# A change to a kernel

A Trainium2 kernel in raw Bass. Each change is traced through the code before it is run; then its result is given, and at the end why.

## The inputs

From the reference program:

~~~python
kernel_name = 'mk_prb_d2_jaxref_r8_c8ced8'
~~~

The reference program's inputs, by name, type and shape:

~~~text
L0_attn_x: float32 [2, 512, 256]
L0_attn_Wq: float32 [256, 128]
L0_attn_Wk: float32 [256, 128]
L0_attn_Wkg1: float32 [256, 16]
L0_attn_Wkg2: float32 [16, 128]
L0_attn_bkg2: float32 [128]
L0_attn_Wv: float32 [256, 256]
L0_attn_Wg: float32 [256, 256]
L0_attn_bg: float32 [256]
L0_attn_Wo: float32 [256, 256]
L0_attn_ln1_w: float32 [256]
L0_attn_ln2_w: float32 [256]
L0_attn_W1: float32 [256, 704]
L0_attn_W3: float32 [256, 704]
L0_attn_W2: float32 [704, 256]
L0_ffn_w_gate_up: float32 [2048, 256]
L0_ffn_w_proj: float32 [256, 1024]
L1_attn_w_qkv: float32 [256, 768]
L1_attn_b_qkv: float32 [768]
L1_attn_w_out: float32 [256, 256]
L1_attn_b_out: float32 [256]
L1_ffn_Wq: float32 [256, 256]
L1_ffn_Wk: float32 [256, 256]
L1_ffn_Wv: float32 [256, 256]
L1_ffn_Wo: float32 [256, 256]
L1_ffn_w_ln1: float32 [256]
L1_ffn_w_ln2: float32 [256]
L1_ffn_Wr: float32 [8, 256]
L1_ffn_Wg: float32 [8, 512, 256]
L1_ffn_Wu: float32 [8, 512, 256]
L1_ffn_Wd: float32 [8, 256, 512]
~~~

## The kernel

This version passes the check below. Parts that the changes do not touch are left out, as marked.

~~~python
import math
import numpy as np
import concourse.bass as bass
from concourse import mybir
from concourse.alu_op_type import AluOpType as ALU
F32 = mybir.dt.float32
F32R = mybir.dt.float32r
BF16 = mybir.dt.bfloat16
I32 = mybir.dt.int32
U32 = mybir.dt.uint32
ACT = mybir.ActivationFunctionType
AX = mybir.AxisListType
P = 128
D = 256
KC = D // P
CH = 512
NC = 2
TPC = CH // P
NT = NC * TPC
H = 16
HD = D // H
KD = 8
# ... lines 23 to 25 left out
SWH = sum(SW)
# ... lines 27 to 49 left out
CONST = [("ident", P), ("sel", 8 * P), ("selt", 15 * H), ("rope", TPC * 8), ("iota", 8), ("one", 2), ("mask", P)]
# ... lines 51 to 53 left out
    def tick(self, key):
        self.n += 1
        known = self.order.setdefault(key, self.n)
        assert known == self.n, (key, known, self.n)
        return self.sem, 1
    def upto(self, key):
        return self.sem, self.order.get(key, 1)
def build(nc, orders, w_pack, t_pack, c_pack, vec_pack, bias_pack, x_in, out):
    from contextlib import ExitStack
    ctx = ExitStack()
    with ctx:
# ... lines 65 to 82 left out
        ident = sb("ident", [P], F32)
# ... lines 84 to 86 left out
        maskf = sb("maskf", [P], F32)
        identb = sb("identb", [P], BF16)
        maskb = sb("maskb", [P], BF16)
        vec = sb("vec", [16], F32)
        bias = sb("bias", [1280], F32)
        X = sb("X", [NT, D], F32)
        XN = sb("XN", [NT, D], F32)
        XA = sb("XA", [NT, D], F32)
        XTh = sb("XTh", [KC, NC * CH], F32R)
        XTl = sb("XTl", [KC, NC * CH], F32R)
        x1_at = cursor[0]
        X1h = sb("X1h", [KC, NC * CH], F32R)
        X1l = sb("X1l", [KC, NC * CH], F32R)
# ... lines 100 to 103 left out
        hm = sb("hm", [3, CH], F32)
# ... lines 105 to 124 left out
        m1, _ = plan([("w1h", [2, SWH], F32R), ("w1l", [2, SWH], F32R), ("w3h", [2, SWH], F32R),
# ... lines 126 to 128 left out
        m3, _ = plan([("w2h", [6, D], F32R), ("w2l", [6, D], F32R)], qka_at)
# ... lines 130 to 140 left out
        L0 = {**r0, **m0, **m1, **m2, **m3, **m4, **m5, **m6}
# ... lines 142 to 146 left out
        qkv_w, _ = plan([("qkv0h", [2 * 768], F32R), ("qkv0l", [2 * 768], F32R), ("qkv1h", [2 * 768], F32R),
# ... lines 148 to 151 left out
        l1a, _ = plan([("P3", [2, 3, 4, CH], BF16)], o)
        l1c, o2 = plan([("qkt", [3, CH], F32), ("rr", [2, CH], F32), ("rt", [2, 32, 4], F32)], mlp_at)
        wo_w, _ = plan([("wo0h", [512], F32R), ("wo0l", [512], F32R), ("wo1h", [512], F32R), ("wo1l", [512], F32R),
                        ("wrh", [256], F32R), ("wrl", [256], F32R)], x1_at)
        pta, _ = plan([("PTa", [4, 1280], F32)], mlp_at)
        ew = []
        for s in range(2):
            q, _ = plan([(f"{w}{s}_{x}", [1024], F32R) for w in ("eg", "eu", "ed") for x in "hl"], slot_at[s])
            ew.append(q)
        L1 = {**l1, **l1a, **l1b, **l1c, **pta}
        CONSTS = 16 * (len(CONST) + 2)
        Wh, Wl = {}, {}
# ... lines 164 to 174 left out
        def flat(t):
            a = t[:]
            return a if len(a.shape) == 2 else a.rearrange("p a b -> p (a b)")
        def wv(t, n):
            return flat(t).rearrange("p (k n) -> p k n", n=n)
        banks = [ctx.enter_context(nc.psum_tensor(f"bank{i}", [P, CH], F32)) for i in range(8)]
        pieces = nc.dram_tensor("pieces", [4, 3, 512, CH], BF16).ap()
        s_const = sem("constants_loaded")
        s_x = [sem("x0_loaded"), sem("x1_loaded")]
        s_stg = [sem(f"stage{i}_loaded") for i in range(NSTG)]
# ... lines 185 to 192 left out
        mm = tally("products_done")
# ... lines 194 to 196 left out
        lo = tally("low_parts")
        proj = tally("projection_copied")
        dproj = tally("projection_taken")
        decay = tally("decay_ready")
        sgl = tally("silu_g_ready")
# ... lines 202 to 238 left out
        setup = tally("constants_cast")
# ... lines 240 to 250 left out
            return [s for s in range(len(steps)) if steps[s][0] == u]
        FF = [s for c in range(NC) for s in steps_of(("ff", c))]
        SWS = [s for c in range(NC) for s in steps_of(("sw", c))]
        MOE = [s for u in units if u[0] not in ("ff", "sw") for s in steps_of(u)]
        LAG = 2
# ... lines 256 to 267 stand in the diff
            if 0 <= i - 2 < N_GLA:
                ORDER.append(("read", i - 2))
            if last_in is not None:
                ORDER.append(("hm", last_in))
                last_in = None
            if i < N_GLA:
                ORDER.append(("rep", i))
            if i in ff_slot:
                last_in = ff_slot[i]
                ORDER.append(("in", last_in))
            if 0 <= i - 3 < N_GLA:
                ORDER.append(("red", i - 3))
            if i in ff_slot and last_in >= LAG:
                ORDER.append(("out", last_in - LAG))
                if (last_in - LAG) % FF_STEPS == FF_STEPS - 1:
                    ORDER.append(("ss", (last_in - LAG) // FF_STEPS))
# ... lines 284 to 292 stand in the diff
                [("wo", 1, 0), ("wo", 1, 1)], [("rms", 1, 0)], [("xat", 1, 0), ("xat", 1, 1)],
                [("swout", 0)], [("ln", 0, 0)], [("ln", 0, 1)], [("l1", 0, "xt", 0), ("l1", 0, "xt", 1)],
                [("l1", 0, "x1", 0), ("l1", 0, "x1", 1)]]
        for i, s in enumerate(SWS):
            ORDER += [("in", s), ("hm", s)]
            if i >= LAG:
                ORDER.append(("out", s - LAG))
# ... lines 300 to 323 left out
        after = {}
# ... lines 325 to 386 left out
        def stack(sp, n, h0=0, h1=H):
            for j in range(6):
                for dst, row, part in ((stacks[n % 2][0], 0, PIECE_Q[j]), (stacks[n % 2][1], 256, PIECE_K[j])):
                    src = pieces[n, part, row + HD * h0:row + HD * h1, :].rearrange("(h r) t -> r h t", r=HD)
                    sp.dma_start(dst[HD * j:HD * (j + 1), h0:h1, :], src).then_inc(s_stack[n % 2][h0 // 8], 16)
        @block.sync
        def _(sp):
            sp.dma_start(X[:, 0:TPC, :], x_in[0].rearrange("(t p) d -> p t d", p=P)).then_inc(s_x[0], 16)
            o = 0
            for (name, n), t in zip(CONST, (ident, L0["wf"], L0["selt"], rope, iota8, one, maskf)):
                src = c_pack[:, o:o + n]
                dst = flat(t)[:, 0:n]
                sp.dma_start(dst, src).then_inc(s_const, 16)
                o += n
            sp.dma_start(vec[:], vec_pack).then_inc(s_const, 16)
            sp.dma_start(bias[:], bias_pack).then_inc(s_const, 16)
            sp.dma_start(X[:, TPC:NT, :], x_in[1].rearrange("(t p) d -> p t d", p=P)).then_inc(s_x[1], 16)
            def load(j):
                if j >= NSTG:
                    sp.wait_ge(*w_split.upto(j - NSTG))
                _n, _c, m, src = JOBS[j]
                sp.dma_start(stg[:, j % NSTG, 0:m], w_pack[:, src:src + m]).then_inc(s_stg[j % NSTG], 16)
# ... lines 409 to 411 left out
            sp.wait_ge(*setup.upto("sel"))
            for i, p in enumerate(PIECES):
                if i >= 2:
                    sp.wait_ge(*t_abs.upto((PIECES[i - 2], 0)))
                sp.dma_start(L0["wf"][:, i % 2, :], t_pack[:, p * CH:(p + 1) * CH]).then_inc(s_wf[i % 2], 16)
            for j in range(n0, LAST_JOB["qkv1"] + 1):
                load(j)
            for n in range(4):
                sp.wait_ge(*p_l.upto(4 * n + 3))
                for pc in range(3):
                    sp.dma_start(pieces[n, pc].rearrange("(b r) t -> r b t", r=P), L1["P3"][:, n % 2, pc]).then_inc(s_pw, 16)
                if n == 0:
                    sp.wait_ge(s_pw, 48)
                    stack(sp, 0)
            sp.wait_ge(s_pw, 4 * 48)
            sp.wait_ge(*mm.upto(("v", N_TILES // 2 - 1)))
# ... lines 428 to 430 left out
            for n in (2, 3):
                for half in range(2):
                    sp.wait_ge(*mm.upto(("st", H * (n - 2) + 8 * half + 7, 2)))
# ... lines 434 to 436 left out
            for c in range(NC):
                for t in range(TPC):
                    sp.wait_ge(*ydone.upto(((("moe", NE - 1), c), t)))
                sp.dma_start(out[c].rearrange("(t p) d -> p t d", p=P), X[:, c * TPC:(c + 1) * TPC, :]).then_inc(s_out, 16)
            sp.wait_ge(s_out, 32)
        @block.tensor
        def _(pe):
            held = {}
            def claim(b, who, key):
                if b in held:
                    pe.wait_ge(*held[b][0].upto(held[b][1]))
                held[b] = (who, key)
# ... lines 449 to 452 left out
            def product(outap, terms, start=True, stop=True, **kw):
                n = len(terms)
                for i, (a, b_) in enumerate(terms):
                    last = nc.tensor.matmul(outap, a, b_, start=start and i == 0, stop=stop and i == n - 1, **kw)
                return last
            def feature(b, w, n, col, M, xh, xl, c):
                h_, l_ = wv(Wh[w], n), wv(Wl[w], n)
                cs = slice(c * CH, (c + 1) * CH)
                terms = []
                for k in range(KC):
                    terms += [(h_[:, k, col:col + M], xh[:, k, cs]), (h_[:, k, col:col + M], xl[:, k, cs]),
                              (l_[:, k, col:col + M], xh[:, k, cs])]
                return product(banks[b][0:M, :], terms)
            def token(outap, w, n, col, N, xh, xl, t, **kw):
                h_, l_ = wv(Wh[w], n), wv(Wl[w], n)
                ts = slice(t * P, (t + 1) * P)
                terms = []
                for k in range(KC):
                    terms += [(xh[:, k, ts], h_[:, k, col:col + N]), (xh[:, k, ts], l_[:, k, col:col + N]),
                              (xl[:, k, ts], h_[:, k, col:col + N])]
                return product(outap, terms, **kw)
# ... lines 474 to 480 stand in the diff
                    for k in range(KC):
                        b = c * 4 + (v == "x1") * 2 + k
# ... lines 483 to 489 stand in the diff
                        ("kg1", P, 0, lo, ("kg", 0, c)), ("q", P, 0, proj, ("q", c)), ("k", P, 0, dproj, ("k", c)),
                        ("v", D, 0, lo, ("v", 0, c, 0)), ("v", D, P, lo, ("v", 0, c, 1))]):
# ... lines 492 to 510 stand in the diff
                    last = nc.tensor.transpose(bb[:, q * P:(q + 1) * P], L0["wq"][:, PIECES.index(p) % 2, q * P:(q + 1) * P],
                                               identb[:])
                last.then_inc(*mm.tick(("tern", p)))
            def mlp_in(s, gb, ub):
                (kind, c), m, n = steps[s]
                for b, gate, who in ((gb, True, sgr), (ub, False, hmr)):
                    claim(b, who, s)
                    key = ("gate" if gate else "up", s)
                    cs = slice(c * CH, (c + 1) * CH)
                    if kind == "ff":
# ... lines 521 to 523 left out
                        terms = [(L0["wgu"][:, k, col:col + P], x[:, k, cs]) for k in range(KC) for x in (XTh, XTl)]
                        product(banks[b][:], terms).then_inc(*mm.tick(key))
                    elif kind == "sw":
                        feature(b, "w1" if gate else "w3", SWH, SWO[m], SW[m], X1h, X1l, c).then_inc(*mm.tick(key))
                    else:
                        feature(b, f"{'eg' if gate else 'eu'}{kind[1]}", EI, m * P, P, XTh, XTl, c).then_inc(*mm.tick(key))
            def mlp_out(s, yb):
# ... lines 531 to 537 left out
                M = SW[m] if kind == "sw" else P
# ... lines 539 to 572 left out
            def replicate(i):
                c, d = i // H, i % H
                if d == 0:
                    for h2 in range(2):
                        pe.wait_ge(*lo.upto(("v", 0, c, h2)))
                claim(d % 2, ug, i)
                cs = slice(c * CH, (c + 1) * CH)
                product(banks[d % 2][:], [(L0["sel"][:, d % 8, :], L0["VTh"][:, d // 8, cs]),
                                          (L0["sel"][:, d % 8, :], L0["VTl"][:, d // 8, cs])]).then_inc(*mm.tick(("rep", i)))
# ... lines 582 to 598 left out
            def qk_project(u):
# ... lines 600 to 602 left out
                if u % TPC == 0:
                    for k in range(KC):
                        pe.wait_ge(*lo.upto((("xt", "x1")[a], 1, c, k)))
# ... lines 606 to 662 left out
            def attend(q, j):
                n = q // 4
                c, a = n // 2, n % 2
                if j == 0:
# ... lines 667 to 672 left out
                    claim(6, o_sb, q)
# ... lines 674 to 678 left out
                                            pt[:, hh, PT_AT[j]:PT_AT[j] + w], start=j == 0, stop=j == 3,
                                            skip_group_check=True)
                if j == 3:
                    last.then_inc(*pv.tick(q))
            def attend_rows(q):
# ... lines 684 to 693 stand in the diff
                elif op == "tern2":
                    to_products(it[1])
                elif op == "in":
                    if it[1] in SWS and steps[it[1]][1] == 0:
                        c = steps[it[1]][0][1]
                        for k in range(KC):
                            pe.wait_ge(*lo.upto(("xat", 0, c, k)))
                        for w in ("w1", "w3"):
                            wait_w(w)
                    if it[1] in MOE and steps[it[1]][1] == 0:
                        (_, e), c = steps[it[1]][0]
                        for k in range(KC):
                            pe.wait_ge(*lo.upto(("mt", 1, c, k)))
# ... lines 707 to 721 left out
                elif op == "wo":
                    _, c, pr = it
                    wait_w("o")
                    for k in range(KC):
                        pe.wait_ge(*lo.upto(("got", 0, c, k)))
# ... lines 727 to 731 left out
                elif op == "l1":
                    _, c, v, k = it
# ... lines 734 to 753 left out
                elif op == "at":
                    _, n, k = it
                    pe.wait_ge(*tok.upto(("att", 4 * n + 3)))
                    claim(7, lo, ("at", n, k))
                    transposes(7, lambda t: XA[:, n // 2 * TPC + t, k * P:(k + 1) * P]).then_inc(*mm.tick(("at", n, k)))
                elif op == "wout":
                    _, n, pr = it
                    c, a = n // 2, n % 2
                    for k in range(KC):
                        pe.wait_ge(*lo.upto(("at", n, k)))
# ... lines 764 to 768 left out
                elif op == "mt":
                    _, c, k = it
# ... lines 771 to 773 left out
                elif op == "lg":
                    c = it[1]
                    for k in range(KC):
                        pe.wait_ge(*lo.upto(("mt", 1, c, k)))
                    wait_w("wr")
                    claim(7, proj, ("lg", c))
                    feature(7, "wr", P, 0, P, XTh, XTl, c).then_inc(*mm.tick(("lg", c)))
                elif op == "lgt":
                    c = it[1]
                    pe.wait_ge(*proj.upto(("lg", c)))
                    claim(7, dproj, ("lgt", c))
                    transposes(7, lambda t: L1["lgT"][:, t * P:(t + 1) * P]).then_inc(*mm.tick(("lgt", c)))
        @block.scalar
        def _(act):
            def link(ins):
                ins.then_inc(*act_chain.tick(act_chain.n))
                act.wait_ge(*act_chain.upto(act_chain.n - 1))
            def high(dst, b, key, scale=None, M=P):
                act.wait_ge(*mm.upto(key))
                src = banks[b][0:M, :]
                if scale is None:
                    ins = nc.scalar.copy(dst, src)
                else:
# ... lines 797 to 809 stand in the diff
                high(L0["KGh"][:], 0, ("kg", 0, c))
                act.wait_ge(*mm.upto(("q", c)))
# ... lines 812 to 829 stand in the diff
                if i < 8:
                    dst = L0["wgu"][:, :, 2 * i * P:(2 * i + 2) * P].rearrange("p k (r n) -> p r k n", n=P)
                    src = src.rearrange("p (r k n) -> p r k n", r=2, k=2)
                else:
# ... lines 834 to 837 left out
            def absolute(p):
                i = PIECES.index(p)
                act.wait_ge(s_wf[i % 2], 16 * (i // 2 + 1))
                if i >= 1:
                    act.wait_ge(*t_done.upto(PIECES[i - 1]))
                link(nc.scalar.copy(L0["wb"][:], L0["wf"][:, i % 2, :]))
                nc.scalar.activation(L0["ab"][:], L0["wb"][:], ACT.Abs).then_inc(*t_abs.tick((p, 0)))
                if i >= 2:
                    act.wait_ge(*t_sgn.upto(PIECES[i - 2]))
                nc.scalar.activation(L0["sgn"][:, i % 2, :], L0["wb"][:], ACT.Sign).then_inc(*t_abs.tick((p, 1)))
                act.wait_ge(*t_abs.upto((p, 1)))
            def mlp_gate(s, gb):
                (kind, c), m, n = steps[s]
                M = SW[m] if kind == "sw" else P
# ... lines 852 to 854 left out
                nc.scalar.activation(sg[0:M, s % 2, :], banks[gb][0:M, :], ACT.Silu).then_inc(*sgr.tick(s))
            def mlp_high(s):
                (kind, c), m, n = steps[s]
                M = SW[m] if kind == "sw" else P
# ... lines 859 to 861 left out
                nc.scalar.copy(ah[0:M, s % 3, :], hm[0:M, s % 3, :]).then_inc(*ahr.tick(s))
                if kind == "ff":
                    if s >= 1:
                        act.wait_ge(*(accr if s - 1 < FF_STEPS else accr2).upto(s - 1))
                    nc.scalar.activation(L0["sq"][:, 0, :], hm[:, s % 3, :], ACT.Square).then_inc(*sqr.tick(s))
# ... lines 867 to 875 left out
            def qk_scaled(u):
# ... lines 877 to 881 left out
                nc.scalar.copy(L1["qkt"][:, u % 3, D:2 * D], banks[u % 2][:, D:2 * D]).then_inc(*qk_act.tick(("qkt", u)))
            def exps(g):
# ... lines 884 to 889 left out
                        act.wait_ge(s_pw, 4 * 48)
                pt = L1["PTa" if q % 2 == 0 else "PTb"]
                for i_, (b, lo_, w) in enumerate(((3, 0, 512), (4, 512, 512), (5, 1024, 256))):
                    act.wait_ge(*mm.upto(("st", g, i_)))
# ... lines 894 to 900 stand in the diff
                elif op == "in":
                    mlp_gate(it[1], mlp_banks(it[1])[0])
                elif op == "hm":
                    mlp_high(it[1])
                elif op == "ot":
                    _, c, half = it
                    act.wait_ge(*red.upto(c * H + 8 * half + 7))
# ... lines 908 to 910 left out
                elif op == "gn" and it[2] == 0:
                    act.wait_ge(*tok.upto(("cen", it[1])))
                    nc.scalar.activation(flat(L0["otok"]), flat(L0["cen"]), ACT.Square).then_inc(*g_sq.tick(it[1]))
                elif op in ("got", "xat"):
                    _, c, k = it
                    high(X1h[:, k, c * CH:(c + 1) * CH], spare(c, k), (op, 0, c, k),
                         scale=None if op == "got" else vec[:, 2 + k:3 + k])
                elif op == "l1":
                    _, c, v, k = it
                    cs = slice(c * CH, (c + 1) * CH)
# ... lines 921 to 950 left out
                elif op == "at":
                    _, n, k = it
                    high(XTh[:, k, n // 2 * CH:(n // 2 + 1) * CH], 7, ("at", n, k))
                elif op == "mt":
                    _, c, k = it
                    high(XTh[:, k, c * CH:(c + 1) * CH], 7, ("mt", 1, c, k), scale=vec[:, 6 + k:7 + k])
                elif op == "lg":
                    act.wait_ge(*mm.upto(("lg", it[1])))
                    nc.scalar.copy(L1["lgT"][:], banks[7][:]).then_inc(*proj.tick(("lg", it[1])))
                elif op == "lgt":
                    act.wait_ge(*dproj.upto(("gap", it[1])))
                    nc.scalar.activation(small[:, 11, 0:TPC], small[:, 10, 0:TPC], ACT.Exp).then_inc(*gate_e.tick(it[1]))
        @block.vector
        def _(dve):
# ... lines 965 to 968 left out
            def link(ins):
                tell(ins)
                told()
# ... lines 972 to 986 left out
            def norm_stats(layer, c):
                stats(X, c)
                v, r1, vv, r2 = (small[:, i, 0:TPC] for i in range(4))
                link(nc.vector.tensor_scalar(v, mv[:, :, 1], EPS, None, ALU.add))
                rsqrt(r1, v, TPC, 4)
                link(nc.vector.tensor_tensor(vv, r1, r1, ALU.mult))
                link(nc.vector.tensor_tensor(vv, vv, mv[:, :, 1], ALU.mult))
                link(nc.vector.tensor_scalar(vv, vv, EPS, None, ALU.add))
                rsqrt(r2, vv, TPC, 4)
                link(nc.vector.tensor_tensor(r2, r2, r1, ALU.mult))
            def norm_rows(layer, c):
                r1, r2 = small[:, 1, 0:TPC], small[:, 3, 0:TPC]
                for t in range(TPC):
                    g = c * TPC + t
                    nc.vector.tensor_scalar(XN[:, g, :], X[:, g, :], mv[:, t, 0:1], r1[:, t:t + 1], ALU.subtract,
                                            ALU.mult).then_inc(*dve_chain.tick(dve_chain.n))
                    nc.vector.tensor_scalar(XA[:, g, :], X[:, g, :], mv[:, t, 0:1], r2[:, t:t + 1], ALU.subtract,
                                            ALU.mult).then_inc(*xn_ready.tick((layer, c, t)))
                dve.wait_ge(*xn_ready.upto((layer, c, TPC - 1)))
            def low(dst, b, hi_t, key, scale=None):
                dve.wait_ge(*hi.upto(key))
                if scale is None:
                    ins = nc.vector.tensor_tensor(dst, banks[b][:], hi_t.bitcast(F32), ALU.subtract)
# ... lines 1010 to 1054 stand in the diff
                scl, half, thr = small[:, 5, 0:G // 2].bitcast(BF16), small[:, 7, 0:G // 2].bitcast(BF16), small[:, 6, 0:G]
                g3 = lambda t: t[:].rearrange("p (g n) -> p g n", n=64)
                spread = lambda t: t.unsqueeze(2).broadcast_to([P, G, 64])
                dve.wait_ge(*t_abs.upto((p, 0)))
                link(nc.vector.tensor_reduce(thr, g3(L0["ab"]), AX.X, ALU.add))
                link(nc.vector.tensor_scalar(scl, thr, 1.0 / 64, 1e-8, ALU.mult, ALU.max))
                link(nc.vector.tensor_scalar(half, scl, 0.5, None, ALU.mult))
                link(nc.vector.tensor_tensor(g3(L0["ms"]), g3(L0["ab"]), spread(half), ALU.is_gt))
                link(nc.vector.tensor_tensor(g3(L0["ms"]), g3(L0["ms"]), spread(scl), ALU.mult))
                link(nc.vector.tensor_tensor(L0["dl"][:], L0["ms"][:], L0["ab"][:], ALU.subtract))
                if i >= 1:
                    dve.wait_ge(*t_sgn.upto(PIECES[i - 1]))
                nc.vector.tensor_tensor(L0["rs"][:], L0["ab"][:], L0["dl"][:], ALU.add).then_inc(*t_done.tick(p))
                dve.wait_ge(*t_done.upto(p))
            def mlp(s, ub):
                (kind, c), m, n = steps[s]
# ... lines 1071 to 1076 stand in the diff
                        dve.wait_ge(*sqr.upto(s - 3))
                nc.vector.tensor_tensor(hm[0:M, s % 3, :], sg[0:M, s % 2, :], banks[ub][0:M, :], ALU.mult).then_inc(*hmr.tick(s))
            def sum_squares(s):
                if s not in FF or steps[s][0][1] == 0 or s in squares_summed:
                    return
                squares_summed.add(s)
# ... lines 1083 to 1086 left out
                else:
                    dve.wait_ge(*accr2.upto(s - 1))
                    ins = nc.vector.tensor_tensor(L0["acc"][:, c, :], L0["acc"][:, c, :], L0["sq"][:, 0, :], ALU.add)
                ins.then_inc(*accr2.tick(s))
            squares_summed = set()
            def ff_out(c):
# ... lines 1093 to 1095 left out
                nc.vector.tensor_scalar(v, banks[4][:, 0:TPC], 1.0 / 1024, EPS_F32, ALU.mult, ALU.add).then_inc(*dproj.tick(("ss", c)))
                dve.wait_ge(*dproj.upto(("ss", c)))
                rsqrt(r, v, TPC, 4)
                for t in range(TPC):
                    g = c * TPC + t
                    nc.vector.scalar_tensor_tensor(X[:, g, :], banks[6 + t // 2][:, t % 2 * D:(t % 2 + 1) * D], r[:, t:t + 1],
                                                   X[:, g, :], ALU.mult, ALU.add).then_inc(*ydone.tick((u, t)))
# ... lines 1103 to 1110 stand in the diff
                    .then_inc(*ug.tick(i))
            def gla_scan(i):
                c = i // H
                dve.wait_ge(*ug.upto(i))
                if i >= 2:
                    dve.wait_ge(*qs.upto(i - 2))
                nc.vector.tensor_tensor_scan(L0["S"][:, i % 2, :], L0["AT"][:, c * CH:(c + 1) * CH], L0["U"][:, i % 3, :], 0.0,
                                             ALU.mult, ALU.add).then_inc(*sc.tick(i))
            def rows_in(c, pr):
                dve.wait_ge(*mm.upto(("otok", c, pr)))
                nc.vector.tensor_copy(L0["otok"][:, 2 * pr:2 * pr + 2, :].rearrange("p t d -> p (t d)"),
                                      banks[spare(c, pr)][:]).then_inc(*dproj.tick(("otok", c, pr)))
            def group_norm(c, stage):
# ... lines 1124 to 1127 left out
                if stage == 0:
                    for pr in range(2):
                        dve.wait_ge(*dproj.upto(("otok", c, pr)))
# ... lines 1131 to 1143 left out
                else:
                    link(nc.vector.tensor_tensor(nat(L0["cen"]), nat(L0["cen"]), wide(rs_), ALU.mult))
                    for pr in range(2):
                        dve.wait_ge(*sgl.upto((c, pr)))
                    nc.vector.tensor_tensor(L0["cen"][:], L0["cen"][:], XA[:, c * TPC:(c + 1) * TPC, :], ALU.mult)\
                        .then_inc(*tok.tick(("got", c)))
            def rms_rows(c, dst, key):
# ... lines 1151 to 1155 left out
                for t in range(TPC):
                    tell(nc.vector.tensor_scalar(dst[:, t, :], XA[:, c * TPC + t, :], r[:, t:t + 1], None, ALU.mult)) \
                        if t < TPC - 1 else \
                        nc.vector.tensor_scalar(dst[:, t, :], XA[:, c * TPC + t, :], r[:, t:t + 1], None, ALU.mult)\
                        .then_inc(*tok.tick((key, c)))
            def sw_out(c):
                u = ("sw", c)
                for pr in range(2):
                    dve.wait_ge(*y.upto(steps_of(u)[-1]))
                    t0 = c * TPC + 2 * pr
                    link(nc.vector.tensor_tensor(XA[:, t0:t0 + 2, :], banks[6 + pr][:].rearrange("p (t d) -> p t d", t=2),
                                                 XA[:, t0:t0 + 2, :], ALU.add))
                    for i in range(2):
# ... lines 1169 to 1175 stand in the diff
                if u >= 2:
                    dve.wait_ge(*p_l.upto(u - 2))
                nc.vector.tensor_tensor(b4(L1["rr"][:, u % 2, :]), b4(banks[4 + u % 2][:]), part3(u, 0), ALU.subtract)\
                    .then_inc(*p_r.tick(u))
            def v_rows(u):
                n, pr = u // TPC, u // 2
                a, t0 = n % 2, n // 2 * TPC + u % TPC - 1
                dve.wait_ge(*mm.upto(("v", pr)))
                dst = L1[f"Va{a}"][:, t0:t0 + 2, :, 0:HD]
                src = banks[6 + pr % 2][:].rearrange("p (t h d) -> p t h d", t=2, h=H)
                if a == 0:
                    for i in range(2):
                        ins = nc.vector.tensor_tensor(dst[:, i], src[:, i],
# ... lines 1189 to 1194 left out
            def qk_rows(u):
# ... lines 1196 to 1203 left out
                for dst, src, w in ((rt[:, 0], qv[:, :, 0:4], wide(0, 4)), (rt[:, 1, :, 0:2], qv[:, :, 2:4], wide(4, 2)),
                                    (rt[:, 1, :, 2:4], qv[:, :, 0:2], wide(6, 2))):
                    nc.vector.tensor_tensor(dst, src, w, ALU.mult).then_inc(*dve_chain.tick(dve_chain.n))
                dve.wait_ge(*dve_chain.upto(dve_chain.n - 1))
                nc.vector.tensor_tensor(qv[:, :, 0:4], rt[:, 0], rt[:, 1], ALU.add).then_inc(*tok.tick(("qkt", u)))
# ... lines 1209 to 1246 left out
            def out_rows(n, pr):
# ... lines 1248 to 1251 left out
                t0 = c * TPC + 2 * pr
                src = banks[7][:].rearrange("p (t d) -> p t d", t=2)
                dst, add = ((X, X), (XA, XN))[a]
                nc.vector.tensor_tensor(dst[:, t0:t0 + 2, :], src, add[:, t0:t0 + 2, :], ALU.add)\
                    .then_inc(*dproj.tick(("wout", n, pr)))
            def router(c):
                dve.wait_ge(*mm.upto(("lgt", c)))
                nc.vector.tensor_copy(L1["lgs"][:], banks[7][:].rearrange("p (t n) -> p t n", n=P)[:, :, 0:8])\
                    .then_inc(*dproj.tick(("lgt", c)))
                dve.wait_ge(*dproj.upto(("lgt", c)))
# ... lines 1262 to 1267 left out
                nc.vector.tensor_tensor(small[:, 10, 0:TPC], m8[:, :, 1], m8[:, :, 0], ALU.subtract).then_inc(*dproj.tick(("gap", c)))
# ... lines 1269 to 1276 left out
                for t in range(TPC):
                    tell(nc.vector.tensor_scalar(w1_[:, t], iota8[:], idx[:, t, 0:1], p1[:, t:t + 1], ALU.is_equal, ALU.mult))
                    tell(nc.vector.tensor_scalar(w2_[:, t], iota8[:], idx[:, t, 1:2], p2[:, t:t + 1], ALU.is_equal, ALU.mult))
                told()
                link(nc.vector.tensor_tensor(cw[:, c * TPC:(c + 1) * TPC, :], w1_, w2_, ALU.add))
            def moe_out(u):
                (_, e), c = u
# ... lines 1284 to 1286 left out
                    dve.wait_ge(*ydone.upto(((("moe", e - 1), c), TPC - 1)))
                for t in range(TPC):
                    g = c * TPC + t
                    nc.vector.scalar_tensor_tensor(X[:, g, :], banks[yb + t // 2][:, t % 2 * D:(t % 2 + 1) * D],
# ... lines 1291 to 1297 stand in the diff
                elif op == "tern0":
                    quantize(it[1])
                elif op == "hm":
                    mlp(it[1], mlp_banks(it[1])[1])
                    sum_squares(it[1] - 1)
                elif op == "ss":
                    sum_squares(NC * FF_STEPS - 1 if it[1] == 1 else -1)
# ... lines 1305 to 1311 left out
                elif op in ("got", "xat"):
                    _, c, k = it
                    cs = slice(c * CH, (c + 1) * CH)
                    low(X1l[:, k, cs], spare(c, k), X1h[:, k, cs], (op, 0, c, k),
                        scale=None if op == "got" else vec[:, 2 + k:3 + k])
                elif op == "wo":
                    _, c, pr = it
                    dve.wait_ge(*mm.upto(("wo", c, pr)))
                    t0 = c * TPC + 2 * pr
                    nc.vector.tensor_tensor(XA[:, t0:t0 + 2, :], banks[spare(c, pr)][:].rearrange("p (t d) -> p t d", t=2),
                                            XN[:, t0:t0 + 2, :], ALU.add).then_inc(*dproj.tick(("wo", c, pr)))
                elif op == "rms":
                    for pr in range(2):
                        dve.wait_ge(*dproj.upto(("wo", it[1], pr)))
# ... lines 1326 to 1330 left out
                elif op == "l1":
                    _, c, v, k = it
                    cs = slice(c * CH, (c + 1) * CH)
# ... lines 1334 to 1350 left out
                elif op == "at":
                    _, n, k = it
                    cs = slice(n // 2 * CH, (n // 2 + 1) * CH)
# ... lines 1354 to 1356 left out
                elif op == "xm":
                    c = it[1]
                    for pr in range(2):
                        dve.wait_ge(*dproj.upto(("wout", 2 * c + 1, pr)))
# ... lines 1361 to 1366 left out
                elif op == "mt":
                    _, c, k = it
                    cs = slice(c * CH, (c + 1) * CH)
# ... lines 1370 to 1375 left out
        def _(pool):
            def split_job(j):
# ... lines 1378 to 1381 left out
                nc.gpsimd.tensor_scalar(h_, src, 1.0, 0.0, ALU.mult, ALU.add).then_inc(*pool_chain.tick(pool_chain.n))
# ... lines 1383 to 1390 left out
            def sign(p):
# ... lines 1392 to 1394 left out
                if i >= 2:
                    pool.wait_ge(*mm.upto(("tern", PIECES[i - 2])))
                nc.gpsimd.tensor_tensor(L0["wq"][:, i % 2, :], L0["rs"][:], L0["sgn"][:, i % 2, :], ALU.mult)\
                    .then_inc(*t_sgn.tick(p))
            def mlp(s):
                (kind, c), m, n = steps[s]
                M = SW[m] if kind == "sw" else P
                pool.wait_ge(*ahr.upto(s))
                nc.gpsimd.tensor_tensor(al[0:M, s % 3, :], hm[0:M, s % 3, :], ah[0:M, s % 3, :].bitcast(F32),
                                        ALU.subtract).then_inc(*alr.tick(s))
                if kind == "ff" and c == 0:
                    pool.wait_ge(*sqr.upto(s))
                    if m == 0:
                        ins = nc.gpsimd.tensor_scalar(L0["acc"][:, c, :], L0["sq"][:, 0, :], 1.0, 0.0, ALU.mult, ALU.add)
                    else:
                        pool.wait_ge(*accr.upto(s - 1))
                        ins = nc.gpsimd.tensor_tensor(L0["acc"][:, c, :], L0["acc"][:, c, :], L0["sq"][:, 0, :], ALU.add)
                    ins.then_inc(*accr.tick(s))
            def read_out(i):
                c = i // H
# ... lines 1415 to 1422 stand in the diff
            for it in ORDER:
                op = it[0]
                if op == "tern1":
                    sign(it[1])
                elif op == "read":
                    read_out(it[1])
                elif op == "hm":
                    mlp(it[1])
                elif op == "w":
                    if it[1] == "w2":
                        pool.wait_ge(*red.upto(N_GLA - 1))
                    elif it[1] in ("w1", "w3"):
                        pool.wait_ge(*y.upto(FF[-1]))
                    elif it[1] in ("wo0", "wo1", "wr"):
                        pool.wait_ge(*mm.upto(("v", N_TILES // 2 - 1)))
                    else:
                        pool.wait_ge(*mm.upto(("st", 3 * H - 1, 2)))
# ... lines 1440 to 1466 left out
                elif op == "ew":
                    _, e, k = it
# ... lines 1469 to 1471 left out
def pack_inputs(inp):
# ... lines 1473 to 1500 left out
    pr = f["L0_ffn_w_proj"].reshape(2, P, 1024).transpose(1, 0, 2).reshape(P, -1)
    t_pack = np.concatenate([gu, pr], 1)
    vec = np.zeros((P, 16), np.float32)
# ... lines 1504 to 1509 left out
def constants():
    ident = np.eye(P, dtype=np.float32)
    r = np.arange(P)
    sel = (r[:, None, None] == (np.arange(8)[None, :, None] * H + (r // KD)[None, None, :])).astype(np.float32)
# ... lines 1514 to 1525 left out
def kernel(**inputs):
    import concourse.bacc as _bacc
    from concourse.bass_utils import run_bass_kernel_spmd as _run
    w_pack, t_pack, vec, bias = pack_inputs(inputs)
# ... lines 1530 to 1545 left out
~~~

## The check

Each version is built for the chip and then run in the instruction-level simulator with its race detector on. The run must end, and the outputs must be finite and agree with the reference within bounds. A version can fail by a data race, a semaphore race, a deadlock, NaN or inf, wrong values, a read of memory that it has not written, or a refusal by the build. The simulator fills memory that was never written with NaN and refuses most reads of bytes that still belong to an earlier tile.

## Change 1, to the kernel above

~~~diff
--- before.py
+++ after.py
@@ -256,12 +256,22 @@
         n1 = len(SWS) // 2
         PIECES = [0, 4, 8, 10, 1, 5, 2, 6, 9, 11, 3, 7]
         N_GLA = NC * H
-        ff_slot = {6 + 29 * s // 20: s for s in FF}
+        ff_slot = {4 + 3 * s // 2: s for s in FF}
         later = {10: [("ot", 0, 0)], 18: [("ot", 0, 1)], 20: [("otok", 0, 0)], 21: [("otok", 0, 1)], 22: [("gn", 0, 0)],
                  23: [("gn", 0, 1)], 24: [("gn", 0, 2)], 25: [("got", 0, 0)], 26: [("got", 0, 1), ("ot", 1, 0)],
                  27: [("wo", 0, 0)], 28: [("wo", 0, 1)], 29: [("rms", 0, 0)], 31: [("xat", 0, 0)], 32: [("xat", 0, 1)],
                  34: [("ot", 1, 1)]}
-        ORDER, last_in = [], None
+        def pieces_at(slot):
+            return [(f"tern{stage}", PIECES[slot - stage]) for stage in (2, 1, 0) if 0 <= slot - stage < len(PIECES)]
+        T_AHEAD = 3
+        ORDER = [("norm", 0, 0), ("norm", 0, 1), ("norm", 1, 0), ("tr", 0), ("norm", 1, 1), ("cast",), ("proj", 0), ("tr", 1),
+                 ("z", 0)] + pieces_at(0) + [("e1", 0), ("proj", 1), ("sp", 0)] + pieces_at(1)
+        ORDER += [("z", 1)] + pieces_at(2) + [("e1", 1)]
+        later[0] = [("sp", 1)]
+        for c in range(NC):
+            for pr in range(2):
+                later[1 + 2 * c + pr] = [("silug", c, pr)]
+        last_in = None
         for i in range(N_GLA + 3):
             if 0 <= i - 1 < N_GLA:
                 ORDER.append(("scan", i - 1))
@@ -284,9 +294,7 @@
             if i - 1 in ff_slot and ff_slot[i - 1] == FF[-1]:
                 ORDER += [("out", s) for s in FF[-LAG:]] + [("ss", NC - 1)]
                 ORDER += [("w", n) for n in ("w1", "w3")]
-            for stage in (2, 1, 0):
-                if 0 <= i - stage < len(PIECES):
-                    ORDER.append((f"tern{stage}", PIECES[i - stage]))
+            ORDER += pieces_at(i + T_AHEAD)
             ORDER += later.get(i, [])
         ORDER.append(("w", "w2"))
         tail = [[("otok", 1, 0), ("otok", 1, 1)], [("gn", 1, 0)], [("gn", 1, 1)], [("gn", 1, 2), ("got", 1, 0), ("got", 1, 1)],
@@ -474,7 +482,7 @@
             def wait_w(name):
                 pe.wait_ge(*w_split.upto(LAST_JOB[name]))
             pe.wait_ge(s_const, CONSTS)
-            for c in range(NC):
+            def rows_to_features(c):
                 for t in range(TPC):
                     pe.wait_ge(*xn_ready.upto((0, c, t)))
                 for v, src in (("xt", XN), ("x1", XA)):
@@ -483,7 +491,7 @@
                         key = (v, 0, c, k)
                         claim(b, lo, key)
                         transposes(b, lambda t: src[:, c * TPC + t, k * P:(k + 1) * P]).then_inc(*mm.tick(key))
-            for c in range(NC):
+            def project(c):
                 for k in range(KC):
                     pe.wait_ge(*lo.upto(("x1", 0, c, k)))
                 for b, (w, n, col, who, key) in enumerate([
@@ -492,19 +500,20 @@
                     wait_w(w)
                     claim(b, who, key)
                     feature(b, w, n, col, P, X1h, X1l, c).then_inc(*mm.tick(key))
+                wait_w("kg2")
+                pe.wait_ge(*lo.upto(("kg", 0, c)))
+                claim(7, dproj, ("z", c))
+                product(banks[7][:], [(Wh["kg2"][:], L0["KGh"][:]), (Wh["kg2"][:], L0["KGl"][:]),
+                                      (Wl["kg2"][:], L0["KGh"][:])]).then_inc(*mm.tick(("z", c)))
                 wait_w("g")
                 for pr in range(2):
                     claim(5 + pr, dproj, ("g", c, pr))
                     for i in range(2):
                         last = token(banks[5 + pr][:, i * D:(i + 1) * D], "g", D, 0, D, X1h, X1l, c * TPC + 2 * pr + i)
                     last.then_inc(*mm.tick(("g", c, pr)))
-                wait_w("kg2")
-                pe.wait_ge(*lo.upto(("kg", 0, c)))
-                claim(7, dproj, ("z", c))
-                product(banks[7][:], [(Wh["kg2"][:], L0["KGh"][:]), (Wh["kg2"][:], L0["KGl"][:]),
-                                      (Wl["kg2"][:], L0["KGh"][:])]).then_inc(*mm.tick(("z", c)))
             def to_products(p):
                 pe.wait_ge(*t_sgn.upto(p))
+                pe.wait_ge(*setup.upto("identb"))
                 claim(3, t_put, p)
                 bb = banks[3][:].bitcast(BF16)
                 for q in range(4):
@@ -684,10 +693,15 @@
                 pe.wait_ge(*o_sb.upto(q))
                 claim(7, tok, ("att", q))
                 transposes(7, lambda t: L1["Osb"][:, t * P:(t + 1) * P]).then_inc(*mm.tick(("ott", q)))
-            pe.wait_ge(*setup.upto("sel"))
             for it in ORDER:
                 op = it[0]
-                if op == "rep":
+                if op == "tr":
+                    rows_to_features(it[1])
+                elif op == "proj":
+                    project(it[1])
+                elif op == "rep":
+                    if it[1] == 0:
+                        pe.wait_ge(*setup.upto("sel"))
                     replicate(it[1])
                 elif op == "red":
                     reduce(it[1])
@@ -797,13 +811,7 @@
                     ins = nc.scalar.activation(dst, src, ACT.Copy, scale=scale)
                 ins.then_inc(*hi.tick(key))
             act.wait_ge(s_const, CONSTS)
-            for c in range(NC):
-                cs = slice(c * CH, (c + 1) * CH)
-                for k in range(KC):
-                    high(XTh[:, k, cs], c * 4 + k, ("xt", 0, c, k))
-                for k in range(KC):
-                    high(X1h[:, k, cs], c * 4 + 2 + k, ("x1", 0, c, k), scale=vec[:, k:k + 1])
-            for c in range(NC):
+            def project(c):
                 cs = slice(c * CH, (c + 1) * CH)
                 if c == 1:
                     act.wait_ge(*mm.upto(("z", 0)))
@@ -812,18 +820,6 @@
                 nc.scalar.copy(L0["QT"][:, cs], banks[1][:]).then_inc(*proj.tick(("q", c)))
                 high(L0["VTh"][:, 0, cs], 3, ("v", 0, c, 0))
                 high(L0["VTh"][:, 1, cs], 4, ("v", 0, c, 1))
-                act.wait_ge(*dproj.upto(("z", c)))
-                link(nc.scalar.activation(L0["U"][:, 1, :], L0["U"][:, 0, :], ACT.Abs))
-                nc.scalar.activation(L0["U"][:, 1, :], L0["U"][:, 1, :], ACT.Exp, scale=-1.0).then_inc(*decay.tick(("e", c)))
-                act.wait_ge(*dproj.upto(("e1", c)))
-                nc.scalar.activation(L0["U"][:, 1, :], L0["U"][:, 1, :], ACT.Ln).then_inc(*decay.tick(("ln", c)))
-                act.wait_ge(*dproj.upto(("sp", c)))
-                nc.scalar.activation(L0["AT"][:, cs], L0["U"][:, 1, :], ACT.Exp, scale=-1.0 / 16).then_inc(*decay.tick(("a", c)))
-            for c in range(NC):
-                for pr in range(2):
-                    act.wait_ge(*dproj.upto(("g", c, pr)))
-                    v = XA[:, c * TPC + 2 * pr:c * TPC + 2 * pr + 2, :]
-                    nc.scalar.activation(v, v, ACT.Silu).then_inc(*sgl.tick((c, pr)))
             def put(i):
                 act.wait_ge(*mm.upto(("tern", i)))
                 src = banks[3][:].bitcast(BF16)[:, 0:CH]
@@ -894,7 +890,33 @@
                     nc.scalar.activation(pt[:, g % 4, lo_:lo_ + w], banks[b][:, 0:w], ACT.Exp).then_inc(*ex.tick((g, i_)))
             for it in ORDER:
                 op = it[0]
-                if op == "tern0":
+                if op == "tr":
+                    c = it[1]
+                    cs = slice(c * CH, (c + 1) * CH)
+                    for k in range(KC):
+                        high(XTh[:, k, cs], c * 4 + k, ("xt", 0, c, k))
+                    for k in range(KC):
+                        high(X1h[:, k, cs], c * 4 + 2 + k, ("x1", 0, c, k), scale=vec[:, k:k + 1])
+                elif op == "proj":
+                    project(it[1])
+                elif op == "z":
+                    act.wait_ge(*dproj.upto(("z", it[1])))
+                    link(nc.scalar.activation(hm[:, 1, :], hm[:, 0, :], ACT.Abs))
+                    nc.scalar.activation(hm[:, 1, :], hm[:, 1, :], ACT.Exp, scale=-1.0).then_inc(*decay.tick(("e", it[1])))
+                elif op == "e1":
+                    act.wait_ge(*dproj.upto(("e1", it[1])))
+                    nc.scalar.activation(hm[:, 1, :], hm[:, 1, :], ACT.Ln).then_inc(*decay.tick(("ln", it[1])))
+                elif op == "sp":
+                    c = it[1]
+                    act.wait_ge(*dproj.upto(("sp", c)))
+                    nc.scalar.activation(L0["AT"][:, c * CH:(c + 1) * CH], hm[:, 1, :], ACT.Exp, scale=-1.0 / 16)\
+                        .then_inc(*decay.tick(("a", c)))
+                elif op == "silug":
+                    _, c, pr = it
+                    act.wait_ge(*dproj.upto(("g", c, pr)))
+                    v = XA[:, c * TPC + 2 * pr:c * TPC + 2 * pr + 2, :]
+                    nc.scalar.activation(v, v, ACT.Silu).then_inc(*sgl.tick((c, pr)))
+                elif op == "tern0":
                     absolute(it[1])
                 elif op == "tern2":
                     put(it[1])
@@ -1010,45 +1032,19 @@
                 else:
                     ins = nc.vector.scalar_tensor_tensor(dst, banks[b][:], scale, hi_t.bitcast(F32), ALU.mult, ALU.subtract)
                 ins.then_inc(*lo.tick(key))
-            for c in range(NC):
-                dve.wait_ge(s_x[c], 16)
-                norm_stats(0, c)
-                norm_rows(0, c)
-            dve.wait_ge(s_const, CONSTS)
-            nc.vector.tensor_copy(identb[:], ident[:]).then_inc(*setup.tick("identb"))
-            nc.vector.tensor_copy(maskb[:], maskf[:]).then_inc(*setup.tick("maskb"))
-            nc.vector.tensor_copy(flat(L0["sel"]), flat(L0["wf"])[:, 0:8 * P]).then_inc(*setup.tick("sel"))
-            for c in range(NC):
-                cs = slice(c * CH, (c + 1) * CH)
-                for k in range(KC):
-                    low(XTl[:, k, cs], c * 4 + k, XTh[:, k, cs], ("xt", 0, c, k))
-                for k in range(KC):
-                    low(X1l[:, k, cs], c * 4 + 2 + k, X1h[:, k, cs], ("x1", 0, c, k), scale=vec[:, k:k + 1])
-            for c in range(NC):
+            def project(c):
                 cs = slice(c * CH, (c + 1) * CH)
                 low(L0["KGl"][:], 0, L0["KGh"][:], ("kg", 0, c))
                 dve.wait_ge(*mm.upto(("k", c)))
                 nc.vector.tensor_scalar(L0["KT"][:, cs], banks[2][:], HD ** -0.5, None, ALU.mult).then_inc(*dproj.tick(("k", c)))
                 low(L0["VTl"][:, 0, cs], 3, L0["VTh"][:, 0, cs], ("v", 0, c, 0))
                 low(L0["VTl"][:, 1, cs], 4, L0["VTh"][:, 1, cs], ("v", 0, c, 1))
-                for pr in range(2):
-                    dve.wait_ge(*mm.upto(("g", c, pr)))
-                    t0 = c * TPC + 2 * pr
-                    nc.vector.tensor_tensor(XA[:, t0:t0 + 2, :], banks[5 + pr][:].rearrange("p (t d) -> p t d", t=2),
-                                            bias[:, 0:D].unsqueeze(1).broadcast_to([P, 2, D]), ALU.add)\
-                        .then_inc(*dproj.tick(("g", c, pr)))
-                dve.wait_ge(*mm.upto(("z", c)))
-                if c == 1:
-                    dve.wait_ge(*decay.upto(("a", 0)))
-                nc.vector.tensor_scalar(L0["U"][:, 0, :], banks[7][:], vec[:, 8:9], None, ALU.add).then_inc(*dproj.tick(("z", c)))
-                dve.wait_ge(*dproj.upto(("z", c)))
-                nc.vector.tensor_scalar(L0["U"][:, 2, :], L0["U"][:, 0, :], -1.0, 0.0, ALU.mult, ALU.max)\
-                    .then_inc(*dproj.tick(("neg", c)))
-                dve.wait_ge(*decay.upto(("e", c)))
-                nc.vector.tensor_scalar(L0["U"][:, 1, :], L0["U"][:, 1, :], 1.0, None, ALU.add).then_inc(*dproj.tick(("e1", c)))
-                dve.wait_ge(*decay.upto(("ln", c)))
-                nc.vector.tensor_tensor(L0["U"][:, 1, :], L0["U"][:, 1, :], L0["U"][:, 2, :], ALU.add)\
-                    .then_inc(*dproj.tick(("sp", c)))
+            def gate_rows(c, pr):
+                dve.wait_ge(*mm.upto(("g", c, pr)))
+                t0 = c * TPC + 2 * pr
+                nc.vector.tensor_tensor(XA[:, t0:t0 + 2, :], banks[5 + pr][:].rearrange("p (t d) -> p t d", t=2),
+                                        bias[:, 0:D].unsqueeze(1).broadcast_to([P, 2, D]), ALU.add)\
+                    .then_inc(*dproj.tick(("g", c, pr)))
             G = CH // 64
             def quantize(p):
                 i = PIECES.index(p)
@@ -1071,6 +1067,8 @@
                 M = SW[m] if kind == "sw" else P
                 dve.wait_ge(*mm.upto(("up", s)))
                 dve.wait_ge(*sgr.upto(s))
+                if s == 0:
+                    dve.wait_ge(*decay.upto(("a", NC - 1)))
                 if s >= 3:
                     dve.wait_ge(*alr.upto(s - 3))
                     if steps[s - 3][0][0] == "ff":
@@ -1103,8 +1101,9 @@
             def gla_update(i):
                 c = i // H
                 dve.wait_ge(*mm.upto(("rep", i)))
-                if i == 0:
-                    dve.wait_ge(*decay.upto(("a", NC - 1)))
+                if i % H == 0:
+                    dve.wait_ge(*decay.upto(("a", c)))
+                    dve.wait_ge(*dproj.upto(("k", c)))
                 if i >= 3:
                     dve.wait_ge(*sc.upto(i - 3))
                 nc.vector.tensor_tensor(L0["U"][:, i % 3, :], L0["KT"][:, c * CH:(c + 1) * CH], banks[i % 2][:], ALU.mult)\
@@ -1169,7 +1168,6 @@
                         nc.vector.tensor_tensor(X[:, t0 + i, :], X[:, t0 + i, :], XA[:, t0 + i, :], ALU.add)\
                             .then_inc(*ydone.tick((u, 2 * pr + i)))
                 dve.wait_ge(*ydone.upto((u, TPC - 1)))
-            dve.wait_ge(*setup.upto("sel"))
             def part_rest(u):
                 dve.wait_ge(*p_h.upto(u))
                 b4 = lambda t_: t_.rearrange("p (b n) -> p b n", b=4)
@@ -1291,7 +1289,45 @@
                                                    cw[:, g, e:e + 1], X[:, g, :], ALU.mult, ALU.add).then_inc(*ydone.tick((u, t)))
             for it in ORDER:
                 op = it[0]
-                if op == "scan":
+                if op == "norm":
+                    _, c, stage = it
+                    if stage == 0:
+                        dve.wait_ge(s_x[c], 16)
+                    (norm_stats if stage == 0 else norm_rows)(0, c)
+                elif op == "cast":
+                    nc.vector.tensor_copy(identb[:], ident[:]).then_inc(*setup.tick("identb"))
+                    nc.vector.tensor_copy(maskb[:], maskf[:]).then_inc(*setup.tick("maskb"))
+                    nc.vector.tensor_copy(flat(L0["sel"]), flat(L0["wf"])[:, 0:8 * P]).then_inc(*setup.tick("sel"))
+                elif op == "tr":
+                    c = it[1]
+                    cs = slice(c * CH, (c + 1) * CH)
+                    if c == 0:
+                        dve.wait_ge(s_const, CONSTS)
+                    for k in range(KC):
+                        low(XTl[:, k, cs], c * 4 + k, XTh[:, k, cs], ("xt", 0, c, k))
+                    for k in range(KC):
+                        low(X1l[:, k, cs], c * 4 + 2 + k, X1h[:, k, cs], ("x1", 0, c, k), scale=vec[:, k:k + 1])
+                elif op == "proj":
+                    project(it[1])
+                elif op == "z":
+                    c = it[1]
+                    dve.wait_ge(*mm.upto(("z", c)))
+                    if c == 1:
+                        dve.wait_ge(*decay.upto(("a", 0)))
+                    nc.vector.tensor_scalar(hm[:, 0, :], banks[7][:], vec[:, 8:9], None, ALU.add).then_inc(*dproj.tick(("z", c)))
+                    dve.wait_ge(*dproj.upto(("z", c)))
+                    nc.vector.tensor_scalar(hm[:, 2, :], hm[:, 0, :], -1.0, 0.0, ALU.mult, ALU.max)\
+                        .then_inc(*dproj.tick(("neg", c)))
+                    gate_rows(c, 0)
+                    gate_rows(c, 1)
+                elif op == "e1":
+                    dve.wait_ge(*decay.upto(("e", it[1])))
+                    nc.vector.tensor_scalar(hm[:, 1, :], hm[:, 1, :], 1.0, None, ALU.add).then_inc(*dproj.tick(("e1", it[1])))
+                elif op == "sp":
+                    dve.wait_ge(*dproj.upto(("neg", it[1])))
+                    dve.wait_ge(*decay.upto(("ln", it[1])))
+                    nc.vector.tensor_tensor(hm[:, 1, :], hm[:, 1, :], hm[:, 2, :], ALU.add).then_inc(*dproj.tick(("sp", it[1])))
+                elif op == "scan":
                     gla_scan(it[1])
                 elif op == "rep":
                     gla_update(it[1])
@@ -1415,8 +1451,8 @@
                 pool.wait_ge(*sc.upto(i))
                 if i >= 2:
                     pool.wait_ge(*red.upto(i - 2))
-                if i == 0:
-                    pool.wait_ge(*proj.upto(("q", 1)))
+                if i % H == 0:
+                    pool.wait_ge(*proj.upto(("q", c)))
                 nc.gpsimd.tensor_tensor(L0["QS"][:, i % 2, :], L0["QT"][:, c * CH:(c + 1) * CH], L0["S"][:, i % 2, :],
                                         ALU.mult).then_inc(*qs.tick(i))
             qkv_jobs = [j for j in range(len(JOBS)) if JOBS[j][0] in ("qkv0", "qkv1")]
~~~

### Trace

1. Hunks in order.
- Schedule head: `ff_slot` goes from `6 + 29 * s // 20` to `4 + 3 * s // 2`. `pieces_at` and `T_AHEAD = 3` are new. `ORDER` gets a prologue: `("norm",0,0)`, `("norm",0,1)`, `("norm",1,0)`, `("tr",0)`, `("norm",1,1)`, `("cast",)`, `("proj",0)`, `("tr",1)`, `("z",0)`, a tern0, `("e1",0)`, `("proj",1)`, `("sp",0)`, tern1/tern0, `("z",1)`, tern2/tern1/tern0, `("e1",1)`. `later[0]` to `later[4]` hold `sp` and `silug`.
- Loop body: pieces are appended as `pieces_at(i + T_AHEAD)`.
- PE: the two preamble loops become `rows_to_features(c)` and `project(c)`. The z product (bank 7) moves before the g products (banks 5, 6). `to_products` gains a wait on `setup` "identb". The wait on "sel" moves to the first `rep`.
- ACT: the preamble is cut into the items `tr`, `proj`, `z`, `e1`, `sp`, `silug`. The decay scratch moves from `L0["U"]` to `hm`.
- DVE: the same cut. The g bias add becomes `gate_rows`, called inside `z`. `mlp` at s == 0 gains a wait on `decay` ("a",1). `gla_update` waits per chunk on `decay` and on `dproj` ("k",c). A wait on "sel" goes away.
- Pool: `read_out` waits on `proj` ("q",c) per chunk.

2. DVE normalisation order. Items (0,0), (0,1), (1,0) run stats 0, rows 0, stats 1. Stats 1 overwrite `mv` and `small`, which rows 0 read. Could the overwrite overtake those reads? `norm_rows` ends with `dve.wait_ge(*xn_ready.upto((layer, c, TPC - 1)))`, which follows the last row instruction, and stats 1 issue after it. Between stats 1 and rows 1 only `("tr",0)` runs, and it writes `XTl` and `X1l`. `mv` and `small` survive.

3. Constants. `cast` and `tr` on DVE read `ident`, `maskf`, `wf` and `vec`. `if c == 0: dve.wait_ge(s_const, CONSTS)` in tr 0 precedes all of them in `ORDER`. The SP loads into `wf` still wait for `setup.upto("sel")`, so the DRAM pieces do not overwrite the sel constants before the cast.

4. `("tr",0)` across engines. PE waits for `xn_ready` (0,0,t) and claims banks 0, 1, 2, 3 for ("xt",0,0,0), ("xt",0,0,1), ("x1",0,0,0), ("x1",0,0,1), each held by `lo`. ACT copies out with `high` after `mm`, and DVE subtracts with `low` after `hi`. None of these waits points to a later item. After this, `held` covers banks 0 to 3 only.

5. `("proj",0)` across engines. PE claims bank 0 (kg, `lo`), 1 (q, `proj`), 2 (k, `dproj`), 3 and 4 (v, `lo`), then 7 with `claim(7, dproj, ("z", c))`, then 5 and 6 with `claim(5 + pr, dproj, ("g", c, pr))`. Banks 0 to 3 wait for the lows of tr 0, already ahead on DVE. Banks 4 to 7 are not held yet, so they need no wait. The z product needs `lo` ("kg",0,0), which DVE gives first in its `project(0)`. ACT does KGh, QT and the two VTh parts; DVE does KGl, KT and the two VTl parts. PE can finish the item once weights arrive (the Pool code for that is left out).
State after it: bank 4 is held by `lo` ("v",0,0,1), 5 by `dproj` ("g",0,0), 6 by `dproj` ("g",0,1), 7 by `dproj` ("z",0).

6. `("tr",1)`, which now follows `("proj",0)`. The bank formula is `b = c * 4 + (v == "x1") * 2 + k`, so for c = 1 the banks are 4, 5, 6, 7. `claim` runs `if b in held: pe.wait_ge(*held[b][0].upto(held[b][1]))`.
- Bank 4, key ("xt",0,1,0): PE waits for `lo` ("v",0,0,1), the last instruction of DVE `project(0)`. It arrives.
- Bank 5, key ("xt",0,1,1): PE waits for `dproj` ("g",0,0). Who ticks that? Only `gate_rows(0, 0)`, called only under `elif op == "z"`, after the z and neg ticks.
The `dproj` ticks run ("k",0) = 1, ("z",0) = 2, ("neg",0) = 3, ("g",0,0) = 4. PE therefore needs the value 4.

7. Can DVE reach `("z",0)` without PE? Its `ORDER` has `("tr",1)` before `("z",0)`. In tr 1 it issues `low(XTl[:, 0, cs], 4, ...)`, which completes, then `low(XTl[:, 1, cs], 5, ...)`, which begins with `dve.wait_ge(*hi.upto(key))` for ("xt",0,1,1). That tick comes from ACT's `high(XTh[:, 1, cs], 5, ...)` in tr 1, which begins with `act.wait_ge(*mm.upto(key))` for the same key. That `mm` tick is attached to the transposes that PE has not issued, because it stands at the claim of bank 5.

8. The cycle: PE waits `dproj` >= 4 for bank 5. DVE has ticked `dproj` once, for ("k",0), and waits on `hi` ("xt",0,1,1). ACT waits on `mm` ("xt",0,1,1). PE would give it only after the claim. No other engine increments `dproj`: every printed tick of it is on DVE. In the old order both chunks' transposes preceded every projection, so banks 4 to 7 were free at that point, and the g adds stood in the DVE loop with no transposes behind them. Moving the add into `z` while `tr 1` sits before it makes the loop. Could a later piece of `ORDER` break it? PE, ACT and DVE each follow `ORDER` with blocking waits, so none of the three reaches one. Banks 6 and 7 have the same dependence on ("g",0,1) and ("z",0).

9. Remaining places. The `hm` scratch in `z`, `e1` and `sp`: the first ff product into `hm[:, s % 3]` at s = 0 waits for `decay` ("a",1), and z 1 waits for ("a",0) before overwriting `hm[:, 0]`. That hand-over holds. In `sp`, `neg` is awaited before `hm[:, 2]` is read. `L0["U"]` is no longer scratch, so slot 0 of the GLA is free to be written at i = 0.
KGh on chunk 1 waits for `mm` ("z",0), and KGl is reached on DVE only after `("z",0)`, whose first line waits for the same product. `silug` at slots 1 to 4 precedes the `got` read of XA, which waits on `sgl`. All of this lies behind the stall.

10. Earlier faults: the accesses before `("tr",1)` are ordered by waits such as those on `s_x`, `xn_ready`, `hi`, `lo`, `mm`, `w_split` and `s_const` in the printed lines, and nothing there reads unwritten bytes. The finding in steps 6 to 8 does not depend on timing: PE, ACT and DVE are expected to stop at the second transpose group of chunk 1 on every schedule, so the run should never end.

Verdict before the run: it deadlocks (chance of passing: 3 in 100).

### Result

The version deadlocked.

~~~text
DeadlockException: Deadlock detected!
simulate(): machine quiescent with 49 timeline(s) still parked — deadlock:
  core 0 I-10252: parked on SemWait { wait: SyncWait { sync_type: semaphore, id: 129, ant_name: Some("ternary_weights"), wait_mode: sem_ge_imm, wait_value: Some(1), wait_reg: None }, receive_overhead_ns: 8 }
  core 0 I-192: parked on SemWait { wait: SyncWait { sync_type: semaphore, id: 128, ant_name: Some("ternary_abs"), wait_mode: sem_ge_imm, wait_value: Some(1), wait_reg: None }, receive_overhead_ns: 0 }
  core 0 I-553: parked on SemWait { wait: SyncWait { sync_type: semaphore, id: 125, ant_name: Some("projection_taken"), wait_mode: sem_ge_imm, wait_value: Some(4), wait_reg: None }, receive_overhead_ns: 29 }
  core 0 I-6194: parked on SemWait { wait: SyncWait { sync_type: semaphore, id: 119, ant_name: Some("products_done"), wait_mode: sem_ge_imm, wait_value: Some(14), wait_reg: None }, receive_overhead_ns: 8 }
~~~

## Trying a fix

Steps 6 to 8 hold: "projection_taken" at 4 is PE's claim of bank 5 for ("xt",0,1,1), and "products_done" at 14 is ACT's wait for that same transpose. The two ternary waits lie behind the stall. ("z",0) must precede ("tr",1), which frees banks 5, 6 and 7.

~~~diff
--- before.py
+++ after.py
@@ -265,6 +265,6 @@
             return [(f"tern{stage}", PIECES[slot - stage]) for stage in (2, 1, 0) if 0 <= slot - stage < len(PIECES)]
         T_AHEAD = 3
-        ORDER = [("norm", 0, 0), ("norm", 0, 1), ("norm", 1, 0), ("tr", 0), ("norm", 1, 1), ("cast",), ("proj", 0), ("tr", 1),
-                 ("z", 0)] + pieces_at(0) + [("e1", 0), ("proj", 1), ("sp", 0)] + pieces_at(1)
+        ORDER = [("norm", 0, 0), ("norm", 0, 1), ("norm", 1, 0), ("tr", 0), ("norm", 1, 1), ("cast",), ("proj", 0), ("z", 0),
+                 ("tr", 1)] + pieces_at(0) + [("e1", 0), ("proj", 1), ("sp", 0)] + pieces_at(1)
         ORDER += [("z", 1)] + pieces_at(2) + [("e1", 1)]
         later[0] = [("sp", 1)]
~~~

PE issues the z and g products inside `("proj",0)`, so DVE can finish `("z",0)` and free banks 5, 6 and 7 before it enters `("tr",1)`. The hm hand-overs keep their waits, and the tallies are keyed. The remaining risk is what the stall hid: ternary pieces now run beside chunk 1's projections, and left-out buffer plans could overlap; the earlier ff slots could also meet a held bank. A pass is still the likelier outcome. Chance of passing: 70 in 100.

The patched version passed the check.

The pass confirms that the loop is gone and that nothing it hid fails in the simulator; the patched version was not run on a chip. The patch cures the fault. It gives up placing chunk 1's transposes between the projections and the gate adds. "`("z",0)` must precede `("tr",1)`" is too strong: placing `("tr", 1)` before `("proj", 0)`, as the old loops did, also leaves banks 4 to 7 unheld when `("tr", 1)` claims them; that order was not run.

## Why change 1 failed

A claim must not wait for a tick that any engine in the chain reaches only after a wait that needs the claimed product. Here `b = c * 4 + (v == "x1") * 2 + k` reuses banks whose release the new `ORDER` put later. In the passing kernel both chunks were transposed before any projection, so banks 4 to 7 had no holder.

A chip should hang as well: the cycle lies in the code's own waits, and the Trainium skill's page on hangs lists unsatisfiable semaphore waits as a usual cause (not run).

The trace in hindsight. Steps 6 to 8 decided it, and they hold. The trace did not compute the value 14 of ACT's wait; a recount gives 4 transposes, 5 projections, z and 2 g products, then banks 4 and 5 of chunk 1. Step 5 rested on left-out Pool weight code and step 2 on the left-out body of `stats`. The result bears out that PE gets past bank 4. The hand-over of `hm` in step 9 lay behind the stall and is not tested by the failing run; the patched version, which keeps it, passed in the simulator.

To carry over. When stages of in-order engines are reordered in a shared list, list for each PSUM bank its last holder and check on every engine in the chain that the work for the holder's release tick stands before the first wait that needs the new claimant's product. An item order in which the release comes first is a simple way to get this, but a later release is safe where nothing before it waits for the claimant.
